# A change to a kernel

A Trainium2 kernel in raw Bass. Each change is traced through the code before it is run; then its result is given, and at the end why.

## The inputs

From the reference program:

~~~python
kernel_name = 'mk_decoder_postln_d2_seqx_r2_0e640f'
~~~

The reference program's inputs, by name, type and shape:

~~~text
x: float32 [8, 100, 512]
ctx_1024: float32 [8, 722, 512]
L0_attn_Wq: float32 [512, 512]
L0_attn_bq: float32 [512]
L0_attn_Wk: float32 [512, 512]
L0_attn_bk: float32 [512]
L0_attn_Wv: float32 [512, 512]
L0_attn_bv: float32 [512]
L0_attn_Wo: float32 [512, 512]
L0_attn_bo: float32 [512]
L0_xattn_WQ: float32 [512, 512]
L0_xattn_WK: float32 [512, 512]
L0_xattn_WV: float32 [512, 512]
L0_ffn_gate_w: float32 [512, 8]
L0_ffn_gate_b: float32 [8]
L0_ffn_w1: float32 [8, 512, 512]
L0_ffn_b1: float32 [8, 512]
L0_ffn_w2: float32 [8, 512, 512]
L0_ffn_b2: float32 [8, 512]
L0_ffn_w3: float32 [8, 512, 512]
L0_ffn_b3: float32 [8, 512]
L1_attn_Wq: float32 [512, 512]
L1_attn_Wk: float32 [512, 512]
L1_attn_Wv: float32 [512, 512]
L1_attn_Wo: float32 [512, 512]
L1_attn_W_down_kv: float32 [512, 128]
L1_attn_W_up_k: float32 [128, 512]
L1_attn_W_up_v: float32 [128, 512]
L1_xattn_Wq: float32 [1024, 512]
L1_xattn_bq: float32 [1024]
L1_xattn_Wk: float32 [1024, 512]
L1_xattn_bk: float32 [1024]
L1_xattn_Wv: float32 [1024, 512]
L1_xattn_bv: float32 [1024]
L1_xattn_Wo: float32 [512, 1024]
L1_xattn_bo: float32 [512]
L1_ffn_kernel: bfloat16 [512, 512]
L1_ffn_input_scale: float32 [1]
L1_ffn_kernel_scale: float32 [1]
L1_ffn_bias: bfloat16 [512]
~~~

## The kernel

This version passes the check below. Parts that the changes do not touch are left out, as marked.

~~~python
from contextlib import ExitStack
import numpy as np
import concourse.bass as bass
from concourse import mybir
ALU = mybir.AluOpType
ACT = mybir.ActivationFunctionType
AX = mybir.AxisListType
F32 = mybir.dt.float32
FR = mybir.dt.float32r
BF16 = mybir.dt.bfloat16
I32 = mybir.dt.int32
U32 = mybir.dt.uint32
P = 128
B, T, D = 8, 100, 512
S = 722
# ... lines 16 to 18 left out
N = B * T
HALF = N // 2
KT = -(-S // P)
# ... lines 22 to 24 left out
E = 8
# ... lines 26 to 29 left out
XW = D + E
REGION = 896
MT = 20
SPARE = E * REGION
# ... lines 34 to 36 left out
def constants():
    f = np.float32
    theta = (f(5000.0) ** (f(-2.0) * np.arange(HD // 2, dtype=f) / f(HD))).astype(f)
    theta = np.tile(np.concatenate([theta, theta]), HPC)
    angle = (np.arange(1, T + 1, dtype=f)[None, :] * theta[:, None]).astype(f)
    rot = np.zeros((P, P), f)
    for h in range(HPC):
        for d in range(HD // 2):
            rot[h * HD + d + HD // 2, h * HD + d] = -1.0
            rot[h * HD + d, h * HD + d + HD // 2] = 1.0
    q = np.arange(T)
    causal = np.where(q[None, :] <= q[:, None], 0.0, -1e30).astype(f)
    decay = np.exp(f(-0.01 * 0.01) * np.abs(q[:, None] - q[None, :]).astype(f)).astype(f)
    shrink = f(HD) ** f(-0.5)
    e = np.arange(E)
    tile = np.arange(MT)
# ... lines 53 to 60 stand in the diff
            "causal": causal, "decay": decay,
            "iota8": np.tile(np.arange(E, dtype=f), (P, 1))}
def three(aH, aL, bH, bL):
    return [(aH, bH), (aH, bL), (aL, bH)]
class Pair:
    def __init__(self, hi, lo):
        self.hi, self.lo = hi, lo
    def __getitem__(self, key):
        return Pair(self.hi[key], self.lo[key])
def times(a, b):
    return three(a.hi, a.lo, b.hi, b.lo)
def emit_products(pe, out, products):
    for n, (a, b) in enumerate(products):
        last = pe.matmul(out, a, b, start=(n == 0), stop=(n == len(products) - 1))
    return last
def program(nc, g, out):
    ctx = ExitStack()
    with ctx:
        def sb(name, shape, dt=F32, where=ctx):
            return where.enter_context(nc.sbuf_tensor(name, shape, dt))
        def pair(name, shape, where=ctx):
            return Pair(sb(name + "_hi", shape, FR, where), sb(name + "_lo", shape, FR, where))
        held = []
        def sem(name):
            held.append(nc.alloc_semaphore(name=name))
            return held[-1]
# ... lines 87 to 102 left out
        def product_stage(name, jobs, banks=8, first=0):
            filled, hi_done, lo_done = sem(name + "_filled"), sem(name + "_hi"), sem(name + "_lo")
            with nc.Block() as block:
                @block.tensor
                def _(pe):
                    for n, (emit, view, *_r) in enumerate(jobs):
                        if n >= banks:
                            pe.wait_ge(lo_done, n - banks + 1)
                        emit(nc.tensor, view(ps[:, first + n % banks, :])).then_inc(filled, 1)
                @block.scalar
                def _(act):
                    for n, (emit, view, dst, bias, scale) in enumerate(jobs):
                        act.wait_ge(filled, n + 1)
                        src = view(ps[:, first + n % banks, :])
                        to = dst.hi if isinstance(dst, Pair) else dst
                        nc.scalar.activation(to, src, ACT.Identity, bias=0.0 if bias is None else bias,
                                             scale=scale).then_inc(hi_done, 1)
                @block.vector
                def _(dve):
                    for n, (emit, view, dst, bias, scale) in enumerate(jobs):
                        dve.wait_ge(hi_done, n + 1)
                        if not isinstance(dst, Pair):
                            if n:
                                dve.wait_ge(lo_done, n)
                            dve.sem_inc(lo_done, 1)
                            continue
                        src = view(ps[:, first + n % banks, :])
                        if scale != 1.0:
                            assert bias is None
                            nc.vector.scalar_tensor_tensor(dst.lo, src, scale, dst.hi.bitcast(F32),
                                                           ALU.mult, ALU.subtract).then_inc(lo_done, 1)
                        elif bias is not None:
                            nc.vector.scalar_tensor_tensor(dst.lo, src, bias, dst.hi.bitcast(F32),
                                                           ALU.add, ALU.subtract).then_inc(lo_done, 1)
                        else:
                            nc.vector.tensor_tensor(dst.lo, src, dst.hi.bitcast(F32),
                                                    ALU.subtract).then_inc(lo_done, 1)
        def tile_job(products, dst, rows=P, cols=HALF, bias=None, scale=1.0):
            return (lambda pe, bank: emit_products(pe, bank, products),
                    lambda bank: bank[0:rows, 0:cols], dst, bias, scale)
        def flip_job(blocks, dst, rows=P, cols=512, bias=None):
# ... lines 144 to 149 left out
        def turn_weight(w, dst, nrow=C, ncol=C):
# ... lines 151 to 157 left out
        def project(wT, src, dst, bias=None, scale=1.0, kc=C, mc=C):
            res = []
            for m in range(mc):
                for h in range(2):
# ... lines 162 to 165 left out
                    res.append(tile_job(products, dst[:, m, h * HALF:(h + 1) * HALF],
                                        bias=None if bias is None else bias(m), scale=scale))
            return res
        def split_stage(name, items):
            hi_done, lo_done = sem(name + "_hi"), sem(name + "_lo")
            with nc.Block() as block:
                @block.scalar
                def _(act):
                    for to, src in items:
                        nc.scalar.activation(to.hi, src, ACT.Identity).then_inc(hi_done, 1)
                @block.vector
                def _(dve):
                    for n, (to, src) in enumerate(items):
                        dve.wait_ge(hi_done, n + 1)
                        nc.vector.tensor_tensor(to.lo, src, to.hi.bitcast(F32),
                                                ALU.subtract).then_inc(lo_done, 1)
        def fold_stage(name, chunks, a_rows, b_rows, dst, b_pair=None, extras=(), extra_jobs=()):
            where = ExitStack()
# ... lines 184 to 187 left out
            landed = [sem(f"{name}_landed{i}") for i in range(RAW)]
            hi_done, lo_done, through, out_hi, out_lo, extra_s = (sem(f"{name}_{s}") for s in (
                "hi", "lo", "through", "out_hi", "out_lo", "extra"))
            both = 1 if b_pair is not None else 2
            with nc.Block() as block:
                @block.sync
                def _(sp):
                    for k in range(chunks):
                        if k >= RAW:
                            sp.wait_ge(through, k - RAW + 1)
                        sp.dma_start(ra[:, k % RAW, :], a_rows(k)).then_inc(landed[k % RAW], 16)
                        if b_pair is None:
                            sp.dma_start(rb[:, k % RAW, :], b_rows(k)).then_inc(landed[k % RAW], 16)
                @block.scalar
                def _(act):
                    for k in range(chunks):
                        s = k % RAW
                        act.wait_ge(landed[s], 16 * both * (k // RAW + 1))
                        if k >= RAW:
                            act.wait_ge(through, k - RAW + 1)
# ... lines 208 to 210 left out
                    act.wait_ge(through, chunks)
                    for m in range(C):
                        nc.scalar.activation(dst.hi[:, m, :], ps[:, m, :], ACT.Identity).then_inc(out_hi, 1)
# ... lines 214 to 217 left out
                def _(dve):
                    for k in range(chunks):
                        s = k % RAW
                        dve.wait_ge(hi_done, both * k + 1)
                        nc.vector.tensor_tensor(pa.lo[:, s, :], ra[:, s, :], pa.hi[:, s, :].bitcast(F32),
                                                ALU.subtract).then_inc(lo_done, 1)
                        if b_pair is None:
                            dve.wait_ge(hi_done, both * k + 2)
                            nc.vector.tensor_tensor(pb.lo[:, s, :], rb[:, s, :], pb.hi[:, s, :].bitcast(F32),
                                                    ALU.subtract).then_inc(lo_done, 1)
                    for m in range(C):
                        dve.wait_ge(out_hi, m + 1)
                        nc.vector.tensor_tensor(dst.lo[:, m, :], ps[:, m, :], dst.hi[:, m, :].bitcast(F32),
                                                ALU.subtract).then_inc(out_lo, 1)
                    if extra_jobs:
                        dve.wait_ge(extra_s, len(extra_jobs))
                    for n, (to, src) in enumerate(extra_jobs):
                        if isinstance(to, Pair):
                            nc.vector.tensor_tensor(to.lo, src, to.hi.bitcast(F32), ALU.subtract).then_inc(out_lo, 1)
# ... lines 237 to 257 left out
                def _(sp):
                    for s, loads in zip(landed, groups):
                        for dst, src in loads:
                            sp.dma_start(dst, src).then_inc(s, 16)
# ... lines 262 to 265 left out
                def _(sp):
                    sp.wait_ge(*landed)
        def norm_stage(name, emit, residual, gain=None, turned=True, z=None, plain=None):
            made, added, stat, aggr = (sem(f"{name}_{s}") for s in ("made", "added", "stat", "aggr"))
# ... lines 270 to 327 left out
                def _(pool):
                    per = 2 if gain is not None else 1
                    for b in range(B):
                        pool.wait_ge(aggr, per * (b + 1))
                        nc.gpsimd.tensor_scalar(rstd[0:T, b:b + 1], mv[0:T, b, 1:2], EPS, None,
                                                ALU.add).then_inc(rooted, 1)
                        pool.wait_ge(rooted, 2 * b + 1)
                        nc.gpsimd.tensor_tensor(rstd[0:T, b:b + 1], rstd[0:T, b:b + 1], minus_half[0:T, :],
                                                ALU.pow).then_inc(rooted, 1)
                @block.scalar
                def _(act):
                    if turned:
                        for b in range(B):
                            act.wait_ge(turned_s, b + 1)
                            nc.scalar.activation((xT.hi if plain is None else plain)[:, :, b * T:(b + 1) * T],
                                                 ps[:, 4 + b % 2, 0:C * T].rearrange("p (c t) -> p c t", c=C),
                                                 ACT.Identity).then_inc(hi_done, 1)
# ... lines 345 to 367 left out
        for key, at in ROWS.items():
            table = g[key]
            n = table.shape[0] if len(table.shape) == 2 else table.shape[0] // D
            if len(table.shape) == 1:
                table = table.rearrange("(r i) -> r i", i=D)
            loads.append((rows[at:at + n, :], table))
        started, cleared = sem("started"), nc.alloc_semaphore(name="rows_cleared")
        rows_dram = nc.dram_tensor("expert_rows", [SPARE + P, XW], F32).ap()
# ... lines 376 to 383 left out
            def _(dve):
                nc.vector.memset(nothing[:], 0.0).then_inc(started, 1)
                nc.vector.memset(minus_half[:], -0.5).then_inc(started, 1)
                nc.vector.memset(v[:, :, :, HD:], 1.0).then_inc(started, 1)
                dve.wait_ge(*in_x)
                nc.vector.tensor_copy(identR[:], ident[:]).then_inc(started, 1)
            @block.sync
            def _(sp):
                sp.wait_ge(started, 1)
                sp.dma_start(rows_dram.rearrange("(p r) c -> p r c", p=P),
                             nothing[:].unsqueeze(1).to_broadcast([P, (SPARE + P) // P, XW])).then_inc(cleared, 16)
# ... lines 395 to 408 left out
        def attention_stage(name, q, k, v, yT, masked, decay, phase, rows_landed=None):
# ... lines 410 to 415 left out
            clip, faded, red, sub, ex, tp, kept, pv, rc, yn, residual = (sem(f"{name}_{s}") for s in (
# ... lines 417 to 425 left out
            with nc.Block() as block:
# ... lines 427 to 535 left out
                def _(act):
# ... lines 537 to 541 left out
                    def keep(b):
                        if b >= 2:
                            act.wait_ge(pv, b - 1)
                        for r in range(HPC):
                            key = ("w", b, r)
# ... lines 547 to 550 left out
                    def keep_y(b):
                        key = ("y", b, 0)
# ... lines 553 to 569 left out
                def _(pool):
                    if rows_landed is not None:
                        add_bias(rows_landed, residual)
                    if decay is not None:
                        for b in range(B):
                            for r in range(HPC):
                                pool.wait_ge(clip, unit(b, r))
                                e = E_[:, b % 2, r, :, :]
                                nc.gpsimd.tensor_tensor(e, e, decay[:, :].unsqueeze(1).to_broadcast([T, C, T]),
                                                        ALU.mult).then_inc(faded, 1)
# ... lines 580 to 585 left out
            def _(dve):
                dve.wait_ge(*in_rest)
                nc.vector.tensor_copy(causal[:], causal_f.unsqueeze(1).to_broadcast([T, C, T])).then_inc(masked, 1)
        def value_jobs(srcT, w, dst, kc=C):
# ... lines 590 to 602 left out
        def rope_stage():
            made, biased, swapped, t1s, t2s, added = (sem("rope_" + s) for s in (
# ... lines 605 to 609 left out
            table = lambda t: t[:, :].unsqueeze(1).to_broadcast([P, HALF // T, T])
            by_batch = lambda a: a.rearrange("p (b t) -> p b t", t=T)
            with nc.Block() as block:
# ... lines 613 to 631 left out
                def _(act):
                    for n, (w, m, h, q) in enumerate(jobs):
                        act.wait_ge(made, n + 1)
                        if n >= 4:
                            act.wait_ge(added, n - 3)
                        nc.scalar.activation(f[:, n % 4, :], ps[:, n % 4, 0:HALF], ACT.Identity,
                                             bias=brow("L0_attn_bq" if q else "L0_attn_bk")(m)).then_inc(biased, 1)
                @block.gpsimd
                def _(pool):
                    for n in range(len(jobs)):
                        pool.wait_ge(biased, n + 1)
                        if n >= 2:
                            pool.wait_ge(added, n - 1)
                        nc.gpsimd.tensor_tensor(by_batch(t1[:, n % 2, :]), by_batch(f[:, n % 4, :]),
                                                table(cos_q if jobs[n][3] else cos), ALU.mult).then_inc(t1s, 1)
# ... lines 647 to 677 left out
        def context_stage(name, qT, aT_out, queries_share, phase, scale, rowsum=None, qbk=None,
# ... lines 679 to 694 left out
            RING = 4 if queries_share else 5
# ... lines 696 to 699 left out
            POOL_TILES = (2, 5)
# ... lines 701 to 714 left out
            def lo_ready(eng, b, j):
                if j in POOL_TILES:
                    eng.wait_ge(split_lo_pool, len(POOL_TILES) * b + POOL_TILES.index(j) + 1)
                else:
                    mine = [i for i in range(KT) if i not in POOL_TILES]
                    eng.wait_ge(split_lo, len(mine) * b + mine.index(j) + 1)
            by_part = lambda t, part: t.lo if part else t.hi
            with nc.Block() as block:
# ... lines 723 to 810 left out
                def ready(eng, key):
# ... lines 812 to 819 left out
                def _(act):
# ... lines 821 to 827 left out
                    def turned(b, js):
# ... lines 829 to 872 left out
                    def out_turned(b):
                        key = ("a", b, 0, 0)
# ... lines 875 to 902 left out
                def _(pool):
                    for b in range(B):
                        for n, j in enumerate(POOL_TILES):
                            rw = keys(j)
                            pool.wait_ge(split_hi, KT * b + j + 1)
                            nc.gpsimd.tensor_tensor(cn.lo[0:rw, b % 2, j, :], raw[b % 2][0:rw, j, :],
                                                    cn.hi[0:rw, b % 2, j, :].bitcast(F32),
                                                    ALU.subtract).then_inc(split_lo_pool, 1)
# ... lines 911 to 914 left out
                def _(dve):
                    def split(b, js):
                        for j in js:
                            if j not in POOL_TILES:
                                rw = keys(j)
                                dve.wait_ge(split_hi, KT * b + j + 1)
                                nc.vector.tensor_tensor(cn.lo[0:rw, b % 2, j, :], raw[b % 2][0:rw, j, :],
                                                        cn.hi[0:rw, b % 2, j, :].bitcast(F32),
                                                        ALU.subtract).then_inc(split_lo, 1)
                    def turned(b, js):
                        for j in js:
                            key = ("c", b, j, 1)
# ... lines 927 to 929 left out
                            nc.vector.tensor_copy(tile_to(ct, 1, j), src).then_inc(read[bank(key)], 1)
                    def peaks(b):
                        if not queries_share:
# ... lines 933 to 935 left out
                            nc.vector.tensor_reduce(st[0:T, 0, 0:1],
                                                    ps[0:T, SB:SB + 2, :].rearrange("q i k -> q (i k)")[:, 0:S],
                                                    AX.X, ALU.max).then_inc(peak, 1)
                            dve.wait_ge(peak, b + 1)
                            nc.vector.tensor_scalar(st[0:T, 1, 0:1], st[0:T, 0, 0:1], -scale, None,
                                                    ALU.mult).then_inc(less, 1)
                            return
                        for part in PARTS:
                            src = turned_p(dve, b, *part)
                            i, rows_, j0, j1 = part
                            nc.vector.tensor_reduce(st[0:rows_, 0, j0:j1], src, AX.X, ALU.max).then_inc(peak, 1)
# ... lines 947 to 953 left out
                    def share(b):
                        dve.wait_ge(ex, b + 1)
                        nc.vector.tensor_reduce(st[:, 2, 0:KT], pk[:], AX.X, ALU.add).then_inc(sm, 1)
# ... lines 957 to 959 left out
                        nc.vector.tensor_tensor(pk[:], pk[:], st[:, 3, 0:KT].unsqueeze(2).to_broadcast([P, KT, T]),
                                                ALU.mult).then_inc(even, 1)
                    def weights(b):
                        if queries_share:
                            dve.wait_ge(w_hi, b + 1)
                            nc.vector.tensor_tensor(pT.lo[:], pk[:], pT.hi[:].bitcast(F32),
                                                    ALU.subtract).then_inc(w_lo, 1)
# ... lines 967 to 978 left out
                    def out_split(b):
                        dve.wait_ge(a_hi, b + 1)
                        if not queries_share:
                            nc.vector.scalar_tensor_tensor(a.lo[:, :], ps[0:T, AB, :], st[0:T, 3, 0:1],
                                                           a.hi[:, :].bitcast(F32), ALU.mult,
                                                           ALU.subtract).then_inc(a_lo, 1)
                        else:
                            dve.wait_ge(summed, b + 1)
                            nc.vector.tensor_copy(rowsum[:, b:b + 1], ps[0:T, RING, 0:1]).then_inc(a_done, 1)
                            dve.wait_ge(a_done, b + 1)
                            nc.vector.tensor_tensor(a.lo[:, :], ps[0:T, AB, :], a.hi[:, :].bitcast(F32),
                                                    ALU.subtract).then_inc(a_lo, 1)
                    def out_turned(b):
                        key = ("a", b, 0, 1)
                        src = ready(dve, key)[:, 0:C * T].rearrange("p (c t) -> p c t", c=C)
                        nc.vector.tensor_copy(aT_out.lo[:, :, b * T:(b + 1) * T], src).then_inc(read[bank(key)], 1)
# ... lines 995 to 1047 left out
        landed_part = lambda t, at, n: t[:, at:at + C * n].rearrange("p (c d) -> p c d", c=C)
        land0 = sb("l1_land0", [P, 2 * C * D], F32, landing)
        rk, rv = landed_part(land0, 0, D), landed_part(land0, C * D, D)
        ph = ExitStack()
        indT = sb("indT", [E, N], FR, ph)
        Vn = pair("v_natural", [E, D], ph)
        ff = ExitStack()
        NL = 3
        w = sb("ffn_w", [P, 2, NL, C, D], F32, ff)
# ... lines 1057 to 1074 stand in the diff
        PER = C * N // XW
        rows_own = sb("rows_own", [P, OWN, XW], F32, ff)
        def rows_of_tile(i):
            if i < OWN:
                return rows_own[:, i, :]
            half = xT.hi if i < OWN + PER else xT.lo
# ... lines 1081 to 1087 stand in the diff
        route = sb("route", [P, 4 * E * E + 2 * E + MT * (2 * E + 1)], F32, gt)
        early32, early = sb("earlier32", [T, T], F32, gt), sb("earlier", [T, T], BF16, gt)
        ones = sb("ones", [T, P], BF16, gt)
        lg = sb("logits", [E, B, T], F32, gt)
        gs = sb("gate_stat", [E, 3, B], F32, gt)
        prn = sb("probs", [T, B, E], F32, gt)
        m8 = sb("top8", [T, B, E], F32, gt)
        i8 = sb("top8_index", [T, B, E], U32, gt)
        i8f = sb("top8_index_f", [T, B, E], F32, gt)
        first = sb("chosen1", [T, B, E], F32, gt)
        second = sb("chosen2", [T, B, E], F32, gt)
        ind = sb("chosen", [T, B, E], F32, gt)
        indh = sb("chosen_half", [T, B, E], BF16, gt)
# ... lines 1101 to 1114 stand in the diff
        routed, = issue_stage("in_route", [[(route[:, 0:at0], g["route"]), (early32[:], g["earlier"])]])
        with nc.Block() as block:
            CH = {}
            @block.vector
            def _(dve):
                done = [0]
                def step(ins):
                    ins.then_inc(chain, 1)
                    done[0] += 1
                    dve.wait_ge(chain, done[0])
# ... lines 1125 to 1128 left out
                step(nc.vector.tensor_reduce(gs[:, 0, :], lg[:], AX.X, ALU.max))
                step(nc.vector.tensor_tensor(lg[:], lg[:], gs[:, 0, :].unsqueeze(2).to_broadcast([E, B, T]),
# ... lines 1131 to 1152 left out
                step(nc.vector.tensor_tensor(xa[0:T, :, D:XW], ind[:], prn[:], ALU.mult))
                CH["chosen"] = done[0]
                dve.wait_ge(mm_s, 4)
                step(nc.vector.tensor_tensor(spot[:], ps[0:T, 3, 0:B * E].rearrange("t (b e) -> t b e", e=E),
                                             tables["base"][0:T, :].unsqueeze(1).to_broadcast([T, B, E]), ALU.add))
                nc.vector.tensor_tensor(spot2[:], spot[:], second[:], ALU.mult)
                step(nc.vector.tensor_tensor(spot[:], spot[:], first[:], ALU.mult))
                nc.vector.tensor_reduce(place[:, 0, :], spot[:], AX.X, ALU.add)
                step(nc.vector.tensor_reduce(place[:, 1, :], spot2[:], AX.X, ALU.add))
                step(nc.vector.tensor_copy(places[:], place[:]))
                CH["placed"] = done[0]
                by = lambda t, n: t.rearrange("p (i e) -> p i e", e=n)
                dve.wait_ge(mm_s, 5)
                step(nc.vector.tensor_copy(count[:, 0, :], ps[:, 4, 0:E]))
                NS = REGION // P
                step(nc.vector.tensor_tensor(by(grid[:, 0:E * NS], NS),
# ... lines 1169 to 1197 stand in the diff
            @block.tensor
            def _(pe):
                for h in range(2):
                    mm = emit_products(nc.tensor, ps[0:E, h, 0:HALF],
                                       [(gw[:, k, :], xf[:, k, h * HALF:(h + 1) * HALF]) for k in range(C)])
                    mm.then_inc(mm_s, 1)
                pe.wait_ge(chain, CH["probs"])
                for b in range(B):
                    mm = nc.tensor.transpose(ps[0:T, 2, b * E:(b + 1) * E], lg[:, b, :], ident[0:E, 0:E])
                mm.then_inc(mm_s, 1)
                pe.wait_ge(chain, CH["chosen"])
                nc.tensor.matmul(ps[0:T, 3, 0:B * E], early[:, :], indh[:, :, :].rearrange("t b e -> t (b e)"),
                                 start=True, stop=False, skip_group_check=True)
                for b in range(B - 1):
                    n = B - 1 - b
                    mm = nc.tensor.matmul(ps[0:T, 3, (b + 1) * E:B * E].rearrange("t (b e) -> t b e", e=E),
                                          ones[:, 0:T], indh[:, b:b + 1, :].to_broadcast([T, n, E]),
# ... lines 1215 to 1218 left out
                mm.then_inc(mm_s, 1)
                for b in range(B):
                    mm = nc.tensor.transpose(ps[0:E, 5 + b // 4, b % 4 * T:(b % 4 + 1) * T], ind[:, b, :], ident[0:T, 0:T])
                mm.then_inc(mm_s, 1)
            @block.scalar
            def _(act):
                for h in range(2):
                    act.wait_ge(mm_s, h + 1)
                    nc.scalar.activation(lg[:, 4 * h:4 * h + 4, :].rearrange("e b t -> e (b t)"), ps[0:E, h, 0:HALF],
# ... lines 1228 to 1233 stand in the diff
                pool.wait_ge(chain, CH["placed"])
                for b in range(B):
                    for c in range(2):
                        nc.gpsimd.indirect_dma_start(
                            rows_dram, bass.IndirectOffsetOnAxis(places[:, c, b:b + 1], 0), xa[0:T, b, :], None
# ... lines 1239 to 1272 stand in the diff
                        pe.wait_ge(gathered[i], 16)
# ... lines 1274 to 1280 stand in the diff
                        mm = nc.tensor.transpose(ps[:, 3 + n % 2, c * P:(c + 1) * P], src[:, c * P:(c + 1) * P], ident[:, :])
                    mm.then_inc(turned, 1)
                def layer(n):
# ... lines 1284 to 1291 stand in the diff
                    for k in range(C):
# ... lines 1293 to 1322 stand in the diff
                    act.wait_ge(added, number[i, NL - 1] + 1)
                    nc.scalar.activation(y[:, i % 2, :], y[:, i % 2, :], ACT.Relu).then_inc(rect, 1)
                for n in range(len(units) + LAG):
                    if n < len(units):
# ... lines 1327 to 1333 stand in the diff
                parity = {}
# ... lines 1335 to 1344 stand in the diff
                dve.wait_ge(v_hi, 1)
                nc.vector.tensor_tensor(Vn.lo[:, :], ps[0:E, 5, :], Vn.hi[:, :].bitcast(F32), ALU.subtract
                                        ).then_inc(v_lo, 1)
            @block.gpsimd
            def _(pool):
                for i in range(MT):
                    pool.wait_ge(gathered[i], 16)
                    nc.gpsimd.tensor_tensor(gates[:, i, :], rows_of_tile(i)[:, D:XW], mine[:, i, :],
                                            ALU.mult).then_inc(gated, 1)
        ff.close()
        norm_stage("norm2", lambda pe, bank, b: emit_products(pe, bank, [
# ... lines 1356 to 1370 left out
        kv_sum = sem("kv_sum")
        with nc.Block() as block:
            @block.vector
            def _(dve):
                dve.wait_ge(*in_l1)
                nc.vector.tensor_tensor(rk, rk, rv, ALU.add).then_inc(kv_sum, 1)
                nc.vector.memset(v[:, :, :, HD:], 1.0).then_inc(kv_sum, 1)
# ... lines 1378 to 1386 left out
        product_stage("down", [tile_job([p for k in range(C) for p in times(sT[:, k, m * P:(m + 1) * P], pd[:, k, :])],
                                        wd[:, m, :], cols=LAT) for m in range(C)])
# ... lines 1389 to 1440 left out
        ones = sem("ones1")
        with nc.Block() as block:
            @block.vector
            def _(dve):
                nc.vector.memset(ones_col[:].bitcast(F32), 1.0).then_inc(ones, 1)
                dve.wait_ge(*in_f8)
                nc.vector.reciprocal(sc_in[:, 1:2], sc_in[:, 0:1]).then_inc(ones, 1)
                nc.vector.reciprocal(sc_k[:, 1:2], sc_k[:, 0:1]).then_inc(ones, 1)
                nc.vector.tensor_tensor(sc_in[:, 2:3], sc_in[:, 0:1], sc_k[:, 0:1], ALU.mult).then_inc(ones, 1)
                nc.vector.memset(uz.hi[:].bitcast(F32), 0.0).then_inc(ones, 1)
                nc.vector.memset(uz.lo[:].bitcast(F32), 0.0).then_inc(ones, 1)
# ... lines 1452 to 1460 left out
        def qbk_stage():
            row = sb("x1_row", [1, N], F32, st1)
            made, kept = sem("qbk_made"), sem("qbk_kept")
            with nc.Block() as block:
                @block.tensor
                def _(pe):
                    for h in range(2):
                        emit_products(nc.tensor, ps[:, h, 0:HALF], [
                            p for k in range(C) for p in times(uz[:, k, :], xT[:, k, h * HALF:(h + 1) * HALF])
                        ]).then_inc(made, 1)
                    pe.wait_ge(kept, 2)
                    for b in range(B):
                        mm = nc.tensor.transpose(ps[0:T, 2, b:b + 1], row[0:1, b * T:(b + 1) * T], ident[0:1, 0:1])
                    mm.then_inc(made, 1)
                @block.scalar
                def _(act):
                    for h in range(2):
                        act.wait_ge(made, h + 1)
                        nc.scalar.activation(row[0:1, h * HALF:(h + 1) * HALF], ps[0:1, h, 0:HALF], ACT.Identity,
                                             bias=bb[0:1, 0:1]).then_inc(kept, 1)
                    act.wait_ge(made, 3)
                    nc.scalar.activation(qbk[:, :], ps[0:T, 2, 0:B], ACT.Identity).then_inc(kept, 1)
# ... lines 1483 to 1487 left out
        k_step = sem("kernel_step")
        def kernel_piece(dve, b):
            v_, m_ = k_tmp[0][:], k_tmp[1][:]
            piece = kq[:, b * PIECE:(b + 1) * PIECE]
            steps = [lambda: nc.vector.tensor_scalar(v_, piece, sc_k[:, 1:2], None, ALU.mult)]
            steps += float8_steps(piece, v_, m_)
            for n, emit in enumerate(steps):
                if b or n:
                    dve.wait_ge(k_step, len(steps) * b + n)
# ... lines 1497 to 1515 left out
        rounded, scaled_in, step_s, tps, cps, mms, evs, bss, wide, ident_s = (sem("f8_" + s) for s in (
# ... lines 1517 to 1588 left out
        def _(dve):
            for b in range(B):
                nc.vector.bn_stats(stats[0:T, b, :], y[:, b, :]).then_inc(stat, 1)
                dve.wait_ge(stat, b + 1)
                nc.vector.bn_aggr(mv[0:T, b, :], stats[0:T, b, :]).then_inc(aggr, 1)
            for b in range(B):
                dve.wait_ge(rooted, 2)
                nc.vector.tensor_scalar(x[0:T, b, :], y[:, b, :], mv[0:T, b, 0:1], rstd[0:T, b:b + 1],
                                        ALU.subtract, ALU.mult).then_inc(normed, 1)
        @block.gpsimd
        def _(pool):
            pool.wait_ge(aggr, B)
            nc.gpsimd.tensor_scalar(rstd[0:T, :], mv[0:T, :, 1], EPS, None, ALU.add).then_inc(rooted, 1)
            pool.wait_ge(rooted, 1)
            nc.gpsimd.tensor_tensor(rstd[0:T, :], rstd[0:T, :], minus_half[0:T, :].to_broadcast([T, B]),
                                    ALU.pow).then_inc(rooted, 1)
        @block.sync
        def _(sp):
            for b in range(B):
                sp.wait_ge(normed, b + 1)
                sp.dma_start(out[b], x[0:T, b, :]).then_inc(stored, 16)
            sp.wait_ge(stored, 16 * B)
# ... lines 1611 to 1623 left out
~~~

## The check

Each version is built for the chip and then run in the instruction-level simulator with its race detector on. The run must end, and the outputs must be finite and agree with the reference within bounds. A version can fail by a data race, a semaphore race, a deadlock, NaN or inf, wrong values, a read of memory that it has not written, or a refusal by the build. The simulator fills memory that was never written with NaN and refuses most reads of bytes that still belong to an earlier tile. The race detector takes semaphore waits and drains, with what follows from them, as order. Queue order serves between TensorE's matmuls and transposes, except in the row-tile case below; on another engine it does not order a compute instruction's write after an earlier compute instruction's read, whatever the distance. It also counts as data races, when nothing orders them, two engines on one PSUM bank and 32-partition quadrant, reads included; two matmuls from different row tiles of one tiling mode into one bank and quadrant; and two Pool instructions in which different Q7 cores both read or both write the same 16 partitions, the cores being counted from each operand's start partition. A wait on an engine's compute instruction covers its earlier compute instructions. Most reads of SBUF or PSUM bytes last written under another tensor's name are refused, padding included.

## Change 1, to the kernel above

~~~diff
--- before.py
+++ after.py
@@ -53,8 +53,7 @@
     flat = lambda a: np.tile(np.asarray(a, f).reshape(1, -1), (P, 1))
     route = np.concatenate([
         flat(e * REGION), flat(np.tile(np.arange(REGION // P) * P, (E, 1))), flat(e[None, :] < e[:, None]),
-        flat(np.tile(tile[:, None], (1, E))), flat(np.where(e == 0, 0, np.where(e % 2, 1, -1))),
-        flat(P * tile - REGION), flat(np.tile(e + 1, (MT, 1)))], axis=1)
+        flat(np.tile(tile[:, None], (1, E))), flat(e), flat(P * tile)], axis=1)
     earlier = (np.arange(T)[:, None] < np.arange(T)[None, :]).astype(f)
     return {"route": route, "earlier": earlier, "ident": np.eye(P, dtype=f), "cos": np.cos(angle), "sin": np.sin(angle), "rot": rot,
             "cos_q": (np.cos(angle) * shrink).astype(f), "sin_q": (np.sin(angle) * shrink).astype(f),
@@ -1057,18 +1056,12 @@
         bias = sb("ffn_bias", [P, 2, NL, D], F32, ff)
         expert_w = [g[f"L0_ffn_w{i}"].rearrange("e (c p) o -> p e c o", p=P) for i in (1, 2, 3)]
         expert_b = [g[f"L0_ffn_b{i}"] for i in (1, 2, 3)]
-        w_landed = [nc.alloc_semaphore(name=f"ffn_landed{i}") for i in range(2)]
-        def load_expert(e):
-            for l in range(NL):
-                nc.sync.dma_start(w[:, e % 2, l, :, :], expert_w[l][:, e]).then_inc(w_landed[e % 2], 16)
-                nc.sync.dma_start(bias[:, e % 2, l, :], expert_b[l][e].partition_broadcast(P)
-                                  ).then_inc(w_landed[e % 2], 16)
-        EXPERT_LANDED = 2 * NL * 16
-        with nc.Block() as block:
-            @block.sync
-            def _(sp):
-                load_expert(0)
-                load_expert(1)
+        w_landed = [[sem(f"ffn_landed{i}_{l}") for l in range(NL)] for i in range(2)]
+        def load_layer(r, l, expert):
+            nc.sync.dma_start(w[:, r % 2, l, :, :], expert_w[l][:, bass.ds(expert, 1)].rearrange("p a c o -> p (a c) o")
+                              ).then_inc(w_landed[r % 2][l], 16)
+            nc.sync.dma_start(bias[:, r % 2, l, :], expert_b[l][bass.ds(expert, 1), :].to_broadcast([P, D])
+                              ).then_inc(w_landed[r % 2][l], 16)
         in_l1, = issue_stage("in_l1", [[(rk, natural(g["L1_attn_Wk"])), (rv, natural(g["L1_attn_Wv"])),
                                         (decay[:], g["decay"])]])
         OWN = 8
@@ -1081,7 +1074,7 @@
             at = (i - OWN) % PER * XW
             return half[:, :, :].rearrange("p c n -> p (c n)")[:, at:at + XW].bitcast(F32)
         places = sb("places", [T, 2, B], U32, ff)
-        table = sb("tile_table", [P, 4, MT], I32, ff)
+        table = sb("tile_table", [P, 5, MT], I32, ff)
         mine = sb("tile_expert", [P, MT, E], F32, ff)
         scattered = sem("rows_scattered")
         gt = ExitStack()
@@ -1101,14 +1094,14 @@
         spot = sb("spot", [T, B, E], F32, gt)
         spot2 = sb("spot2", [T, B, E], F32, gt)
         place = sb("place", [T, 2, B], F32, gt)
-        count = sb("count", [P, 3, E], F32, gt)
+        count = sb("count", [P, 5, E], F32, gt)
         grid = sb("grid", [P, MT * E], F32, gt)
         grid2 = sb("grid2", [P, MT * E], F32, gt)
         tf = sb("tile_f", [P, 6, MT], F32, gt)
         tables = {}
         at0 = 0
-        for key, n in (("base", E), ("steps", E * (REGION // P)), ("before", E * E), ("tile", MT * E), ("alt", E),
-                       ("row", MT), ("number", MT * E)):
+        for key, n in (("base", E), ("steps", E * (REGION // P)), ("before", E * E), ("tile", MT * E),
+                       ("expert", E), ("row", MT)):
             tables[key] = route[:, at0:at0 + n]
             at0 += n
         chain, mm_s, lg_s = sem("gate_chain"), sem("gate_mm"), sem("gate_act")
@@ -1169,29 +1162,49 @@
                                              count[:, 0, :].unsqueeze(2).to_broadcast([P, E, NS]),
                                              by(tables["steps"], NS), ALU.is_gt))
                 step(nc.vector.tensor_reduce(count[:, 1, :], by(grid[:, 0:E * NS], NS), AX.X, ALU.add))
-                step(nc.vector.tensor_tensor(by(grid[:, 0:E * E], E), by(tables["before"], E),
-                                             count[:, 1, :].unsqueeze(1).to_broadcast([P, E, E]), ALU.mult))
-                step(nc.vector.tensor_reduce(count[:, 2, :], by(grid[:, 0:E * E], E), AX.X, ALU.add))
-                begins = count[:, 2, :].unsqueeze(1).to_broadcast([P, MT, E])
-                step(nc.vector.tensor_tensor(by(grid[:, :], E), begins, by(tables["tile"], E), ALU.is_le))
-                step(nc.vector.tensor_reduce(tf[:, 0, :], by(grid[:, :], E), AX.X, ALU.add))
-                step(nc.vector.tensor_tensor(by(grid2[:, :], E), by(grid[:, :], E), begins, ALU.mult))
-                step(nc.vector.tensor_reduce(tf[:, 1, :], by(grid2[:, :], E), AX.X, ALU.max))
-                step(nc.vector.tensor_tensor(by(grid2[:, :], E), by(grid[:, :], E),
-                                             tables["alt"].unsqueeze(1).to_broadcast([P, MT, E]), ALU.mult))
-                step(nc.vector.tensor_reduce(tf[:, 2, :], by(grid2[:, :], E), AX.X, ALU.add))
-                step(nc.vector.tensor_tensor(mine[:], by(tables["number"], E),
-                                             tf[:, 0, :].unsqueeze(2).to_broadcast([P, MT, E]), ALU.is_equal))
-                step(nc.vector.scalar_tensor_tensor(tf[:, 3, :], tf[:, 0, :], float(REGION), tables["row"],
+                tiles_of, begin, full, rank = (count[:, n, :] for n in range(1, 5))
+                square = by(grid[:, 0:E * E], E)
+                across = lambda t, n=E: t.unsqueeze(1).to_broadcast([P, n, E])
+                down = lambda t, n: t.unsqueeze(2).to_broadcast([P, n, E])
+                step(nc.vector.tensor_scalar(full, tiles_of, 1.0, None, ALU.min))
+                step(nc.vector.tensor_tensor(square, by(tables["before"], E), across(tiles_of), ALU.mult))
+                step(nc.vector.tensor_reduce(begin, square, AX.X, ALU.add))
+                step(nc.vector.tensor_tensor(square, by(tables["before"], E), across(full), ALU.mult))
+                step(nc.vector.tensor_reduce(rank, square, AX.X, ALU.add))
+                opened, tmp = by(grid[:, :], E), by(grid2[:, :], E)
+                step(nc.vector.tensor_tensor(opened, across(begin, MT), by(tables["tile"], E), ALU.is_le))
+                step(nc.vector.tensor_tensor(opened, opened, across(full, MT), ALU.mult))
+                step(nc.vector.tensor_reduce(tf[:, 0, :], opened, AX.X, ALU.add))
+                step(nc.vector.tensor_tensor(tmp, opened, across(begin, MT), ALU.mult))
+                step(nc.vector.tensor_reduce(tf[:, 1, :], tmp, AX.X, ALU.max))
+                step(nc.vector.tensor_tensor(tmp, opened, across(tables["expert"], MT), ALU.mult))
+                step(nc.vector.tensor_reduce(tf[:, 2, :], tmp, AX.X, ALU.max))
+                step(nc.vector.tensor_tensor(mine[:], across(tables["expert"], MT), down(tf[:, 2, :], MT), ALU.is_equal))
+                step(nc.vector.scalar_tensor_tensor(tf[:, 3, :], tf[:, 2, :], float(REGION), tables["row"],
                                                     ALU.mult, ALU.add))
-                step(nc.vector.scalar_tensor_tensor(tf[:, 4, :], tf[:, 1, :], float(-P), tf[:, 3, :],
+                step(nc.vector.scalar_tensor_tensor(tf[:, 3, :], tf[:, 1, :], float(-P), tf[:, 3, :],
                                                     ALU.mult, ALU.add))
-                step(nc.vector.tensor_scalar(tf[:, 4, :], tf[:, 4, :], float(SPARE), None, ALU.min))
-                step(nc.vector.tensor_scalar(tf[:, 5, 0:E], count[:, 2, :], 1.0, None, ALU.add))
-                step(nc.vector.tensor_copy(table[:, 0:1, :], tf[:, 0:1, :]))
-                step(nc.vector.tensor_copy(table[:, 1:2, :], tf[:, 2:3, :]))
-                step(nc.vector.tensor_copy(table[:, 2:3, :], tf[:, 4:5, :]))
-                step(nc.vector.tensor_copy(table[:, 3:4, 0:E], tf[:, 5:6, 0:E]))
+                step(nc.vector.tensor_scalar(tf[:, 3, :], tf[:, 3, :], float(SPARE), None, ALU.min))
+                same = by(grid2[:, 0:E * E], E)
+                step(nc.vector.tensor_tensor(same, across(rank), down(tables["expert"], E), ALU.is_equal))
+                step(nc.vector.tensor_tensor(same, same, across(full), ALU.mult))
+                step(nc.vector.tensor_tensor(square, same, across(tables["expert"]), ALU.mult))
+                step(nc.vector.tensor_reduce(tf[:, 4, 0:E], square, AX.X, ALU.add))
+                step(nc.vector.tensor_tensor(same, across(rank), down(tables["expert"], E), ALU.is_le))
+                step(nc.vector.tensor_tensor(same, same, across(tiles_of), ALU.mult))
+                step(nc.vector.tensor_reduce(tf[:, 5, 0:E], same, AX.X, ALU.add))
+                step(nc.vector.tensor_tensor(full, tables["expert"],
+                                             tf[:, 0, MT - 1:MT].to_broadcast([P, E]), ALU.subtract))
+                step(nc.vector.tensor_scalar(full, full, -1.0, float(MT), ALU.is_ge, ALU.mult))
+                step(nc.vector.tensor_tensor(tf[:, 5, 0:E], tf[:, 5, 0:E], full, ALU.add))
+                step(nc.vector.tensor_scalar(tf[:, 5, 0:E], tf[:, 5, 0:E], float(MT), None, ALU.min))
+                nc.vector.tensor_copy(table[:, 0:1, :], tf[:, 0:1, :])
+                nc.vector.tensor_copy(table[:, 2:3, :], tf[:, 3:4, :])
+                nc.vector.tensor_copy(table[:, 3:5, 0:E], tf[:, 4:6, 0:E])
+                step(nc.vector.tensor_scalar(tf[:, 1, :], tf[:, 0, :], 1.0, None, ALU.subtract))
+                step(nc.vector.tensor_copy(table[:, 1:2, :], tf[:, 1:2, :]))
+                step(nc.vector.tensor_scalar(table[:, 1, :], table[:, 1, :], 1, None, ALU.bitwise_and))
+                CH["table"] = done[0]
                 dve.wait_ge(mm_s, 6)
                 for h in range(2):
                     step(nc.vector.tensor_copy(indT[:, h * HALF:(h + 1) * HALF], ps[0:E, 5 + h, 0:HALF]))
@@ -1228,6 +1241,13 @@
                                          ACT.Identity, bias=gb[:]).then_inc(lg_s, 1)
                 act.wait_ge(chain, CH["sub"])
                 nc.scalar.activation(lg[:], lg[:], ACT.Exp).then_inc(lg_s, 1)
+            @block.sync
+            def _(sp):
+                sp.wait_ge(chain, CH["table"])
+                for r in range(2):
+                    expert = sp.value_load(table[0:1, 3, r:r + 1], min_val=0, max_val=E - 1)
+                    for l in range(NL):
+                        load_layer(r, l, expert)
             @block.gpsimd
             def _(pool):
                 pool.wait_ge(cleared, 16)
@@ -1239,34 +1259,42 @@
                         ).then_inc(scattered, 16)
         gt.close()
         RING = 3
-        h_rows = sb("ffn_h", [P, RING, D], F32, ff)
+        h_rows = sb("ffn_h", [P, NL - 1, D], F32, ff)
         hT = sb("ffn_hT", [P, RING, C, P], F32, ff)
         y = sb("ffn_y", [P, 2, D], F32, ff)
         gates = sb("ffn_gates", [P, MT, E], F32, ff)
         gathered = [sem(f"rows_gathered{i}") for i in range(MT)]
-        ready, turned, kept, made, added, gated, rect, used, v_hi, v_lo = (sem("ffn_" + s) for s in (
-            "ready", "turned", "kept", "made", "added", "gated", "relu", "used", "v_hi", "v_lo"))
-        units = [(i0 + s, l) for i0 in range(0, MT, RING) for l in range(NL) for s in range(RING) if i0 + s < MT]
+        ready, made = [sem(f"ffn_ready{l}") for l in range(NL)], [sem(f"ffn_made{l}") for l in range(NL)]
+        turned, kept, added, gated, rect, used, v_hi, v_lo = (sem("ffn_" + s) for s in (
+            "turned", "kept", "added", "gated", "relu", "used", "v_hi", "v_lo"))
+        units = [(t - l, l) for t in range(MT + NL - 1) for l in range(NL) if 0 <= t - l < MT]
         number = {u: n for n, u in enumerate(units)}
-        lasts = [u for u in units if u[1] == NL - 1]
         LAG = 2
         with nc.Block() as block:
             @block.sync
             def _(sp):
-                sp.wait_ge(scattered, 16 * 2 * B)
-                for i in range(MT):
+                def gather(i):
                     row = sp.value_load(table[0:1, 2, i:i + 1], min_val=0, max_val=SPARE)
                     sp.dma_start(rows_of_tile(i), rows_dram[bass.ds(row, P), :]).then_inc(gathered[i], 16)
-                for e in range(E):
-                    if e >= 2:
-                        through = sp.value_load(table[0:1, 3, e - 1:e], min_val=1, max_val=MT + 1)
-                        sp.wait_ge(used, through)
-                        load_expert(e)
-                    sp.wait_ge(w_landed[e % 2], EXPERT_LANDED * (e // 2 + 1))
-                    sp.sem_inc(ready, 1)
+                sp.wait_ge(scattered, 16 * 2 * B)
+                for i in range(2):
+                    gather(i)
+                for r in range(E):
+                    if r >= 2:
+                        expert = sp.value_load(table[0:1, 3, r:r + 1], min_val=0, max_val=E - 1)
+                        through = sp.value_load(table[0:1, 4, r - 2:r - 1], min_val=1, max_val=MT)
+                        for l in range(NL):
+                            sp.wait_ge(made[l], through)
+                            load_layer(r, l, expert)
+                    for l in range(NL):
+                        sp.wait_ge(w_landed[r % 2][l], 2 * 16 * (r // 2 + 1))
+                        sp.sem_inc(ready[l], 1)
+                    if r == 1:
+                        for i in range(2, MT):
+                            gather(i)
             @block.tensor
             def _(pe):
-                parity = {}
+                parity, need = {}, {}
                 def turn(n):
                     i, l = units[n]
                     if l == 0:
@@ -1274,7 +1302,7 @@
                         src = rows_of_tile(i)
                     else:
                         pe.wait_ge(added, number[i, l - 1] + 1)
-                        src = h_rows[:, i % RING, :]
+                        src = h_rows[:, l - 1, :]
                     if n >= 2:
                         pe.wait_ge(kept, n - 1)
                     for c in range(C):
@@ -1284,8 +1312,8 @@
                     i, l = units[n]
                     if l == 0:
                         parity[i] = pe.value_load(table[0:1, 1, i:i + 1], min_val=0, max_val=1)
-                        need = pe.value_load(table[0:1, 0, i:i + 1], min_val=1, max_val=E)
-                        pe.wait_ge(ready, need)
+                        need[i] = pe.value_load(table[0:1, 0, i:i + 1], min_val=1, max_val=E)
+                    pe.wait_ge(ready[l], need[i])
                     pe.wait_ge(kept, n + 1)
                     if n >= RING:
                         pe.wait_ge(added, n - RING + 1)
@@ -1293,30 +1321,28 @@
                         mm = nc.tensor.matmul(ps[:, n % RING, :], hT[:, n % RING, k, :],
                                               w[:, bass.ds(parity[i], 1), l, k, :].rearrange("p a o -> p (a o)"),
                                               start=k == 0, stop=k == C - 1)
-                    mm.then_inc(made, 1)
+                    mm.then_inc(made[l], 1)
                 def total(i):
                     pe.wait_ge(rect, i + 1)
                     pe.wait_ge(gated, i + 1)
                     nc.tensor.matmul(ps[0:E, 5, :], gates[:, i, :], y[:, i % 2, :], start=i == 0, stop=i == MT - 1
                                      ).then_inc(used, 1)
-                pe.sem_inc(used, 1)
                 turn(0)
-                for n in range(len(units)):
+                for n in range(len(units) + LAG):
                     if n + 1 < len(units):
                         turn(n + 1)
-                    layer(n)
+                    if n < len(units):
+                        layer(n)
                     if n >= LAG and units[n - LAG][1] == NL - 1:
                         total(units[n - LAG][0])
-                for n in range(len(units) - LAG, len(units)):
-                    if units[n][1] == NL - 1:
-                        total(units[n][0])
             @block.scalar
             def _(act):
                 def keep(n):
                     i, l = units[n]
                     act.wait_ge(turned, n + 1)
                     if n >= RING:
-                        act.wait_ge(made, n - RING + 1)
+                        before, lb = units[n - RING]
+                        act.wait_ge(made[lb], before + 1)
                     nc.scalar.activation(hT[:, n % RING, :, :], ps[:, 3 + n % 2, :].rearrange("p (c t) -> p c t", c=C),
                                          ACT.Relu if l else ACT.Identity).then_inc(kept, 1)
                 def rectify(i):
@@ -1327,7 +1353,7 @@
                         keep(n)
                     if n >= LAG and units[n - LAG][1] == NL - 1:
                         rectify(units[n - LAG][0])
-                act.wait_ge(used, MT + 1)
+                act.wait_ge(used, MT)
                 nc.scalar.activation(Vn.hi[:, :], ps[0:E, 5, :], ACT.Identity).then_inc(v_hi, 1)
             @block.vector
             def _(dve):
@@ -1335,10 +1361,10 @@
                 for n, (i, l) in enumerate(units):
                     if l == 0:
                         parity[i] = dve.value_load(table[0:1, 1, i:i + 1], min_val=0, max_val=1)
-                    dve.wait_ge(made, n + 1)
+                    dve.wait_ge(made[l], i + 1)
                     if l == NL - 1 and i >= 2:
-                        dve.wait_ge(used, i)
-                    dst = y[:, i % 2, :] if l == NL - 1 else h_rows[:, i % RING, :]
+                        dve.wait_ge(used, i - 1)
+                    dst = y[:, i % 2, :] if l == NL - 1 else h_rows[:, l, :]
                     nc.vector.tensor_tensor(dst, ps[:, n % RING, :],
                                             bias[:, bass.ds(parity[i], 1), l, :].rearrange("p a o -> p (a o)"),
                                             ALU.add).then_inc(added, 1)
~~~

### Trace

1. The hunks in order.
- `constants`: route loses `alt` and `number`; the last fields become `flat(e)` and `flat(P * tile)`.
- FFN setup: `w_landed` becomes 2 x 3 semaphores. `load_expert` becomes `load_layer(r, l, expert)`, writing `w[:, r % 2, l]` and `bias[:, r % 2, l]`. The early load block goes.
- `table` grows from 4 to 5 rows and `count` from 3 to 5.
- Gate chain: computes rank, expert by rank, tile ends and parity. A new sync body loads ranks 0 and 1.
- FFN block: `h_rows` has 2 slots, `ready` and `made` are per layer, units are skewed, and gathers 2..19 move after rank 1. The waits on `used` shift by one.

2. Route width: 8 + 56 + 64 + 160 + 8 + 20 = 316 columns. The allocation is 4·64 + 16 + 20·17 = 612. The dictionary order `base, steps, before, tile, expert, row` matches the concatenation. This closes.

3. Gate arithmetic. `tiles_of, begin, full, rank` are count rows 1..4. Suppose tile counts are 2, 0, 3. Then full is 1, 0, 1, begin is 0, 2, 2 and rank is 0, 1, 1.
- Tile 0 opens expert 0 only, so `tf[:,0]` is 1. Tile 2 opens experts 0 and 2, giving ordinal 2, begin 2, expert 2 and row 2·896 + 256 − 256 = 1792. Correct.
- Row 4 of `tf` maps rank 0 to expert 0 and rank 1 to expert 2. Row 5 gives ends 2 and 5.
- The `is_ge -1` step adds 20 from the last nonempty rank on, clipped to 20. Trailing tiles stay with the last expert, so its end must be 20.
- Values fit the bounds `1..MT` and `0..E-1`.

4. Are the unstepped copies into `table` ordered? They read `tf` rows 0, 3, 4 and 5. The next instruction writes row 1, which none of them reads. Its `step` wait covers the earlier copies. Parity is `(ordinal - 1) & 1`, matching slot `r % 2`. In raw-bit mode the VectorE immediate is a bit pattern; how the builder encodes the integer `1` is not printed. `CH["table"]` follows the parity step, and the sync body waits on it before its `value_load`. That leaves only the encoding open.

5. First loads. `sp.wait_ge(chain, CH["table"])` precedes reads of `table[0:1, 3, 0]` and `[.., 1]`. The weight slice is [P, C, D] after the rearrange, and the bias source is [1, D] broadcast to P. Each pair adds 32 to `w_landed[r % 2][l]`. The waits are 32 for r = 0 and 1, 64 for 2 and 3, up to 128 for 6 and 7. Round r + 2 is issued only after round r's wait, so increments do not mix. This holds. How `sem` recycles its names stands in omitted lines.

6. Unit order: n=0 (0,0); 1 (1,0); 2 (0,1); 3 (2,0); 4 (1,1); 5 (0,2). A middle trip t = 10 gives (10,0), (9,1), (8,2). The last are 54 (19,0), 55 (18,1), 56 (17,2), 57 (19,1), 58 (18,2), 59 (19,2). Total 60.

7. Can one `h_rows` slot per layer be overwritten early? DVE writes slot 0 for (1,0) after `dve.wait_ge(made[0], 2)`. On PE, `turn(2)`, the read of slot 0 for (0,1), is issued in trip n = 1 before `layer(1)`. MATMULs complete in program order by the Trainium skill's TensorE page, so `made[0]` = 2 covers that read. Slot 1 has the same shape: `turn(5)` is before `layer(4)`. The tail agrees: `turn(59)` precedes `layer(58)`. This closes.

8. `hT` and the banks. `keep(n)` waits for `made[lb] >= before + 1` of unit n − 3, the last reader of `hT[n % 3]`. `layer(n)` waits for `added` n − 2, which frees bank n % 3. Turning banks 3 and 4 are freed by `kept` n − 1. Bank 5 is read only after `used` 20.

9. `y`: DVE at tile i waits for `used` i − 1, which is `total(i - 2)`. For i = 19 that is 18, and `total(17)` is issued in trip 58, before `layer(59)`. Trips 60 and 61 issue `total(18)` and `total(19)`. No stall here.

10. Refilling weights. For r = 2, SP reads `through` = b, the end of rank 0, then does `sp.wait_ge(made[l], through)` and `load_layer(r, l, expert)`. Who still reads slot 0 of layer l? For `w`, the readers are PE matmuls up to (b − 1, l), and `made[l] = b` comes from the last of them. The weight overwrite is ordered.

11. `load_layer` also writes `bias[:, r % 2, l, :]`. Its reader is DVE: `nc.vector.tensor_tensor(dst, ps[:, n % RING, :], bias[:, bass.ds(parity[i], 1), l, :]...)`, issued after `dve.wait_ge(made[l], i + 1)`. For tile b − 1 and layer 0 DVE waits for `made[0] >= b`, the same value SP waits for. With two tiles in rank 0, b = 2: unit (1,0) is n = 1, its matmul raises `made[0]` to 2, DVE begins reading bias slot 0 layer 0, and SP issues the DMA that overwrites exactly that slot. The increment that marks the read as finished is `added` = 2.

12. Does any other wait order that read before the DMA? Before it, SP waits for `scattered`, `w_landed` for ranks 0 and 1, and `made[0]`. The first two carry no FFN vector work. The matmul behind `made[0] = b` waited for `added` only to n − 2, so it cannot carry the read of unit n, which follows it. The weight DMA issued just before is no barrier either: SP issues it behind the same wait for `made[l]`, so it carries nothing of the vector read. The removed code waited for `used`, reached through `rect` and `added`, so its DVE reads were complete. The fault is real, and repeats for every refill and layer whose last real tile has a reader.

13. A stall question. SP signals `ready[0]` for r only after `made[2] >= b`. If rank r − 1 has one tile, tile b + 1 belongs to rank r, and (b+1,0) precedes (b−1,2) in PE order. PE then waits for `ready[0]` while SP waits for `made[2]`, a cycle. This needs a middle expert with at most 128 rows, which the printed lines do not decide. Even then the l = 0 bias DMA has already been issued, since SP waits for `made[0]` first.

14. Weighing. The bias overwrite against the DVE read needs no special routing, since rank 0 always has a last tile and round r = 2 always runs. It is met at the first refill, before the possible cycle of step 13 and ahead of the open encoding in step 4 showing as wrong outputs. The forecast is a data race on `bias`, slot 0, layer 0.

Verdict before the run: it fails with a data race (chance of passing: 5 in 100).

### Result

The version failed with a data race.

~~~text
RaceCondition: Single-core race (core 0)
WRITE(ffn_bias) without proper synchronization with prior op READ(ffn_bias) which is DVE instruction #445, but this WRITE is only synchronized with DVE instructions through #444. The current op is SDMA packets on HWDGE queue of SP (qSPDynamicHW) engines 0,1,2,3,4,5,6,7,8,9,10,11,12,13,14,15 (#96 on engine 0).
Prior Instruction I-8653 : DVE TensorTensor out=[dt.float32@ffn_h_set:[[1024, 128], [1, 512]]] in=[dt.float32@ps_set+512:[[4096, 128], [1, 512]], dt.float32@ffn_bias_set:R[DVE_tmp_8658][[3072, 128], [1, 512]]] op=AluOpType.add  update:S[ffn_added]++1
Current Instruction I-5548 :  SP DMACopy out=[dt.float32@ffn_bias_set:[[3072, 128], [1, 512]], R64[SP_bcreg0_lo:SP_bcreg0_hi]] in=[dt.float32@in_L0_ffn_b1_dram_set:R[SP_tmp_5546][[0, 128], [1, 512]], R64[SP_bcreg0_lo:SP_bcreg0_hi]] queue=qSPDynamicHW mode=Copy oob_is_err=True cce_op=AluOpType.bypass single_packet=False ant_dge_precooked=True  update:S[ffn_landed0_0]+=16
Prior Instruction Traceback:
  File
~~~

## Trying a fix

Steps 11 and 12 found it. The message's DVE #445, writing `ffn_h` slot 0 from `ps` bank 1, is unit n = 1, tile 1, layer 0; SP's `ffn_b1` copy counts on `ffn_landed0_0`. Finishing the read needs a per-layer `added`. Step 13's possible cycle sits in the same loop and is mended too.

~~~diff
--- before.py
+++ after.py
@@ -1266,6 +1266,7 @@
         gathered = [sem(f"rows_gathered{i}") for i in range(MT)]
         ready, made = [sem(f"ffn_ready{l}") for l in range(NL)], [sem(f"ffn_made{l}") for l in range(NL)]
-        turned, kept, added, gated, rect, used, v_hi, v_lo = (sem("ffn_" + s) for s in (
-            "turned", "kept", "added", "gated", "relu", "used", "v_hi", "v_lo"))
+        added = [sem(f"ffn_added{l}") for l in range(NL)]
+        turned, kept, gated, rect, used, v_hi, v_lo = (sem("ffn_" + s) for s in (
+            "turned", "kept", "gated", "relu", "used", "v_hi", "v_lo"))
         units = [(t - l, l) for t in range(MT + NL - 1) for l in range(NL) if 0 <= t - l < MT]
         number = {u: n for n, u in enumerate(units)}
@@ -1284,8 +1285,8 @@
                         expert = sp.value_load(table[0:1, 3, r:r + 1], min_val=0, max_val=E - 1)
                         through = sp.value_load(table[0:1, 4, r - 2:r - 1], min_val=1, max_val=MT)
-                        for l in range(NL):
-                            sp.wait_ge(made[l], through)
+                    for l in range(NL):
+                        if r >= 2:
+                            sp.wait_ge(added[l], through)
                             load_layer(r, l, expert)
-                    for l in range(NL):
                         sp.wait_ge(w_landed[r % 2][l], 2 * 16 * (r // 2 + 1))
                         sp.sem_inc(ready[l], 1)
@@ -1302,5 +1303,5 @@
                         src = rows_of_tile(i)
                     else:
-                        pe.wait_ge(added, number[i, l - 1] + 1)
+                        pe.wait_ge(added[l - 1], i + 1)
                         src = h_rows[:, l - 1, :]
                     if n >= 2:
@@ -1317,5 +1318,6 @@
                     pe.wait_ge(kept, n + 1)
                     if n >= RING:
-                        pe.wait_ge(added, n - RING + 1)
+                        before, lb = units[n - RING]
+                        pe.wait_ge(added[lb], before + 1)
                     for k in range(C):
                         mm = nc.tensor.matmul(ps[:, n % RING, :], hT[:, n % RING, k, :],
@@ -1347,5 +1349,5 @@
                                          ACT.Relu if l else ACT.Identity).then_inc(kept, 1)
                 def rectify(i):
-                    act.wait_ge(added, number[i, NL - 1] + 1)
+                    act.wait_ge(added[NL - 1], i + 1)
                     nc.scalar.activation(y[:, i % 2, :], y[:, i % 2, :], ACT.Relu).then_inc(rect, 1)
                 for n in range(len(units) + LAG):
@@ -1368,5 +1370,5 @@
                     nc.vector.tensor_tensor(dst, ps[:, n % RING, :],
                                             bias[:, bass.ds(parity[i], 1), l, :].rearrange("p a o -> p (a o)"),
-                                            ALU.add).then_inc(added, 1)
+                                            ALU.add).then_inc(added[l], 1)
                 dve.wait_ge(v_hi, 1)
                 nc.vector.tensor_tensor(Vn.lo[:, :], ps[0:E, 5, :], Vn.hi[:, :].bitcast(F32), ALU.subtract
~~~

`added[l]` at `through` comes after the last bias read of the old rank and, through `made[l]`, after its last weight read. Each layer is signalled before SP waits for the next, so (b+1,0) no longer waits for (b-1,2), which closes step 13's cycle. Every other wait names the same unit as before. Two more semaphores are taken. The integer immediate of the parity step and values past the first refill remain the main risks. Chance of passing: 85 in 100.

The patched version passed the check.

The run confirms the order: refills behind `added[l]` pass the race detector. It does not show that step 13's cycle was ever reached, since no run had the waits on `added[l]` with the old order of the loop; the patched version was not run on a chip. The patch cures the fault. It gives up an overlap: in a refill, layer l + 1 is not loaded until layer l has landed. By the order of the units, moving only the wait for `added[2]` and its load behind the signal of `ready[0]` would also break the cycle; that was not run.

## Why change 1 failed

The deciding rule is in the check's terms and the code: a wait on the matmul's semaphore covers PE's reads, and says nothing about the vector read that starts behind it. `added[l]` covers both, because the add itself waited for `made[l]`. Before the change, SP waited for `used`, which follows `rect` and so the add. On a chip nothing holds the DMA back either, so a late add could take the next expert's bias; whether timing would expose it was not run.

The trace in hindsight. One detail of step 12 is off: for n = 1 the matmul stands behind `turn(2)`, which waits for `added` = 1, the add of unit n − 1, not n − 2. It still does not reach the add of unit n. Steps 11 and 12 decided it: they found the reader behind `made[l]` and showed that no other wait carries it.

The patched version passed with the parity step unchanged, so the doubt of step 4 about the integer immediate did not turn into wrong values in the simulator. The omitted lines behind `sem` in step 5 did not matter either.

The cycle of step 13 depends on routing, and no run showed it. The patched version does not have it: SP raises `ready[0]` before it waits for `added[2]`, and before layer 0's load of round r it needs `added[0]` of round r − 2 and, in program order, `added[2]` of round r − 3, whose last matmul comes before the first one of round r.

To carry over. When a refill's wait is moved to a semaphore raised by one engine, list every buffer that the refill overwrites and check that each one's last reader, on whichever engine, has finished before that increment or is covered by another wait ahead of the refill.
